# A change to a kernel

A Trainium2 kernel in raw Bass. Each change is traced through the code before it is run; then its result is given, and at the end why.

## The inputs

From the reference program:

~~~python
kernel_name = 'mk_perceiver_d2_seqx_r8_040a48'
~~~

The reference program's inputs, by name, type and shape:

~~~text
x: float32 [16, 64, 128]
ctx_1024: float32 [16, 1601, 128]
L0_xattn_wq: float32 [128, 128]
L0_xattn_bq: float32 [128]
L0_xattn_wk: float32 [128, 128]
L0_xattn_bk: float32 [128]
L0_xattn_wv: float32 [128, 128]
L0_xattn_bv: float32 [128]
L0_xattn_wo: float32 [128, 128]
L0_xattn_bo: float32 [128]
L0_attn_W_KQV: float32 [384, 128]
L0_attn_W_O: float32 [128, 128]
L0_ffn_router_w: float32 [8, 128]
L0_ffn_w1: float32 [128, 1024]
L0_ffn_w2: float32 [1024, 128]
L1_xattn_ln1_w: float32 [128]
L1_xattn_ln1_b: float32 [128]
L1_xattn_ln2_w: float32 [128]
L1_xattn_ln2_b: float32 [128]
L1_xattn_Wq: float32 [128, 1024]
L1_xattn_Wkv: float32 [128, 2048]
L1_xattn_Wo: float32 [1024, 128]
L1_attn_time_decay: float32 [16, 1]
L1_attn_time_first: float32 [16, 1]
L1_attn_time_mix: float32 [1, 1, 128]
L1_attn_Wk: float32 [128, 128]
L1_attn_Wv: float32 [128, 128]
L1_attn_Wr: float32 [128, 128]
L1_attn_Wo: float32 [128, 128]
L1_ffn_w1: float32 [128, 512]
L1_ffn_b1: float32 [512]
L1_ffn_w2: float32 [512, 128]
L1_ffn_b2: float32 [128]
~~~

## The kernel

This version passes the check below. Parts that the changes do not touch are left out, as marked.

~~~python
import math
from contextlib import ExitStack
import concourse.bass as bass
from concourse import mybir
ALU = mybir.AluOpType
ACT = mybir.ActivationFunctionType
AX_X = mybir.AxisListType.X
F32 = mybir.dt.float32
F32R = mybir.dt.float32r
U32 = mybir.dt.uint32
P = 128
D = 128
BATCH, SEQ, CTX = 16, 64, 1601
TOKENS = BATCH * SEQ
TOK_TILES = TOKENS // P
HEADS = 16
PAIRS = HEADS // 2
QUAD = 4
QUADS = PAIRS // QUAD
FULL = CTX // P
TAIL = CTX - FULL * P
BANK = 512
CHUNKS = 4
BODIES = BATCH // 2
SLOTS = 2 * PAIRS
# ... lines 26 to 48 left out
def number_jobs(jobs, n_before):
    table = {}
    for kind in ("first", "mid", "last"):
        found, n = {}, 0
        for s in range(SLOTS):
            m, slot = divmod(s, PAIRS)
# ... lines 55 to 71 left out
def attend(nc, g, lay, ctx):
# ... lines 73 to 130 left out
    def _(pool):
# ... lines 132 to 140 left out
        def body(k, kind):
            for m in range(2):
                if not (kind == "first" and m == 0):
                    make_diag(4 * k + 2 * m - 1, own.number_after(k, kind, PAIRS * m - 3, "a"))
                if not (kind == "last" and m == 1):
                    lay.pool_prepare(pool, k, kind, m)
                make_diag(4 * k + 2 * m, None if kind == "first" and m == 0 else own.number_after(k, kind, PAIRS * m + 1, "a"))
# ... lines 148 to 154 left out
        make_diag(2 * BATCH - 1, own.number_after(BODIES - 1, "last", 13, "a"))
    @block.tensor
    def _(pe):
# ... lines 158 to 174 left out
        def weigh_values(k, i, part):
            e, q = DUOS * k + i, 4 * k + i // 2
            m, u = quad_of(i // 2)
            if part == 0:
# ... lines 179 to 183 left out
            last = lay.pe_values(pe, m, i % 2, range(7 * part, 7 * part + 7))
            last.then_inc(pv_done, 1)
        def body(k, kind):
            for s in range(SLOTS):
                m, n = divmod(s, PAIRS)
                u, j = divmod(n, QUAD)
# ... lines 190 to 207 left out
                i, part = ((s - 3) // 2, 0) if s % 2 else ((s - 4) // 2, 1)
                if not (kind == "first" and i < 0):
                    weigh_values(k, i, part)
# ... lines 211 to 222 left out
        pe.wait_ge(exp_done, BATCH * PAIRS * 2)
# ... lines 224 to 232 left out
    def _(act):
# ... lines 234 to 241 left out
        def at(k, kind, s, pos):
            if (s, pos) in table[kind]:
                what, n = table[kind][s, pos]
                take(what, base(kind, k) + n, (s // PAIRS + 1) % 2, 4 * k + (s - 5) // QUAD)
# ... lines 246 to 284 left out
        take(("norm",), base("last", BODIES - 1) + len(table["last"]), 0, 2 * BATCH - 1)
    @block.vector
    def _(dve):
# ... lines 288 to 290 left out
        def low_halves(k, s, c):
# ... lines 292 to 294 left out
            if c < 3:
                part = (slice(None), slice(4 * c, 4 * c + 4), slice(P * j, P * j + P))
                last = nc.vector.tensor_tensor(p_lo[u][part], turn_ps[c % 2][:].rearrange("p (t q) -> p t q", t=4), p_hi[u][part].bitcast(F32), ALU.subtract)
            else:
                part = (slice(0, TAIL), slice(12, 14), slice(P * j, P * j + P))
                last = nc.vector.tensor_tensor(p_lo[u][part], turn_ps[1][0:TAIL, 0:2 * P].rearrange("p (t q) -> p t q", t=2),
                                               p_hi[u][part].bitcast(F32), ALU.subtract)
# ... lines 302 to 355 left out
        denominators(2 * BATCH - 1, 1)
# ... lines 357 to 359 left out
OCTETS = 2 * BATCH
# ... lines 361 to 369 left out
def job_at(n, s):
# ... lines 371 to 377 left out
    return (what, c, b) if b < BATCH else None
# ... lines 379 to 381 left out
def max_units_at(n, s):
    if n == 0 and s <= 3:
        return [("max", 1, i) for i in range(4 * s, min(4 * s + 4, UNITS))]
    octet, at = divmod(STEPS * n + s + 3, STEPS)
# ... lines 386 to 401 left out
def cross_attention_0(nc, g, dram):
# ... lines 403 to 409 left out
    with ExitStack() as ctx:
# ... lines 411 to 432 left out
        val = [sb(f"val{m}", [P, TILES_A, PAIRS, V_COLS]) for m in range(2)]
# ... lines 434 to 477 left out
        def octet_of(n):
            b, u = divmod(n, QUADS)
# ... lines 480 to 489 left out
        def _(sp):
# ... lines 491 to 495 left out
            def stack_part(b, group, i):
                part = (k_hi, k_lo, k_hi)[i]
                sp.dma_start(stack[32 * i:32 * i + 32, b % 2, group, 0:CTX].bitcast(F32), part[32 * group:32 * group + 32, :].bitcast(F32)).then_inc(stacked[group // 2], 16)
# ... lines 499 to 530 left out
            for b in range(BATCH):
                if b + 1 < BATCH:
# ... lines 533 to 550 left out
        def _(pool):
# ... lines 552 to 590 left out
            for n in range(OCTETS):
                if n % 2 == 0 and n // 2 + 2 < BATCH:
# ... lines 593 to 600 left out
        def _(pe):
# ... lines 602 to 615 left out
            def side_product(side):
# ... lines 617 to 637 left out
                elif what == "shift":
# ... lines 639 to 644 left out
            def weigh_values(t):
                n, s = divmod(t, STEPS)
# ... lines 647 to 657 left out
            def scratch_job(job):
# ... lines 659 to 671 left out
                elif what == "k":
# ... lines 673 to 681 left out
                elif what == "q":
# ... lines 683 to 753 left out
            for n in range(OCTETS):
                for s in range(STEPS):
# ... lines 756 to 760 left out
                    elif s % 2 == 0 and s:
# ... lines 762 to 769 left out
        def _(act):
# ... lines 771 to 781 left out
            def take(job):
# ... lines 783 to 788 left out
                elif what == "k":
# ... lines 790 to 793 left out
                elif what == "q":
                    act.wait_ge(q_split, GROUPS + c - 1)
                    nc.scalar.activation(q_raw[c % 2][:], scratch[0:ONES_AT], ACT.Identity, bias=bqs[:, c:c + 1], scale=SCALE).then_inc(job_taken, 1)
                else:
                    n, rows = (4, P) if c < 3 else (1, TAIL)
                    nc.scalar.activation(val[b % 2][0:rows, 4 * c:4 * c + n, :, 0:16],
                                         scratch[0:rows, 0:n * D].rearrange("p (t j r) -> p t j r", t=n, j=PAIRS), ACT.Copy).then_inc(job_taken, 1)
# ... lines 801 to 826 left out
            for c in range(CHUNKS):
                n, rows = (4, P) if c < 3 else (1, TAIL)
                act.wait_ge(first_values, c + 1)
                nc.scalar.activation(val[0][0:rows, 4 * c:4 * c + n, :, 0:16],
                                     value_bank(c)[0:rows, 0:n * D].rearrange("p (t j r) -> p t j r", t=n, j=PAIRS), ACT.Copy).then_inc(first_taken, 1)
# ... lines 832 to 845 left out
        def _(dve):
            def take_side(side):
# ... lines 848 to 867 left out
                elif what == "shift":
# ... lines 869 to 986 left out
    f.stats, f.mean_var = sb("ctx_stats", [P, FULL + 1, 6]), sb("ctx_mean_var", [P, FULL + 1, 2])
# ... lines 988 to 1006 left out
def load_fold_weights(sp, g, dram, loaded):
    sp.dma_start(g.fold_raw[:, 0:PAIRS, :], dram.L1_xattn_Wq.rearrange("d (n k) -> d n k", k=P)).then_inc(loaded, 16)
    for i in range(2):
        blocks = slice(i * PAIRS, i * PAIRS + PAIRS)
        sp.dma_start(g.fold_raw[:, PAIRS:3 * PAIRS, :][:, blocks, :],
                     dram.L1_xattn_Wkv.rearrange("d (n k) -> d n k", k=P)[:, blocks, :]).then_inc(loaded, 16)
    sp.dma_start(g.fold_raw[:, 3 * PAIRS:4 * PAIRS, :], dram.L1_xattn_Wo.rearrange("(n k) d -> k n d", k=P)).then_inc(loaded, 16)
# ... lines 1014 to 1031 left out
def rest_of_layer_0(nc, g, dram):
    SCALE = E0 ** -0.5
    LAST = TOK_TILES + 2
    HALF = EXPERTS // 2
    with ExitStack() as ctx:
# ... lines 1037 to 1052 left out
        prob_t = sb("prob_t", [P, PAIRS, P])
        rden, attn = sb("rden", [P, PAIRS, 2]), sb("attn", [P, PAIRS, 16])
# ... lines 1055 to 1062 left out
        fold_t = sb("fold_t", [P, 3 * PAIRS, P])
# ... lines 1064 to 1096 left out
        TURNED = 3 * PAIRS
        GROUPS = TURNED // 4
        f_turned, f_made = sem("f_turned"), sem("f_made")
        c_loaded, c_pads, c_half, c_stat, c_aggr, c_eps, c_next = (sem(n) for n in ("c_loaded", "c_pads", "c_half", "c_stat", "c_aggr", "c_eps", "c_next"))
# ... lines 1101 to 1103 left out
        first, LAT = g.first, FULL + 1
# ... lines 1105 to 1134 left out
        def _(pool):
# ... lines 1136 to 1190 left out
            for t in range(LAST + 1):
# ... lines 1192 to 1221 left out
                elif t == 2:
                    centred_context()
                elif t == 3:
                    weighted_context(0)
                    weighted_context(1)
                elif t == 4:
                    split_first_queries()
                    weighted_context(2)
                elif t == 5:
                    weighted_context(3)
                    high_values()
                elif t == 6:
                    low_values()
        @block.tensor
        def _(pe):
            def turn(out, rows):
                return nc.tensor.transpose(out, rows, ident)
            def queries(e, part, bank):
                for i in range(4):
                    mm = nc.tensor.matmul(bank[:, P * i:P * i + P], g.qk[:, 4 * part + i, :], lat_t[:], start=True, stop=True)
# ... lines 1242 to 1249 left out
            def project(a):
                if a:
                    pe.wait_ge(v_bd_done, a)
                for i in range(2 * QUADS):
                    u, part = divmod(i, 2)
                    mm = nc.tensor.matmul(x1_ps, g.act_t[:, u, part, P * a:P * a + P], g.wo_half[:, u, part],
# ... lines 1256 to 1263 left out
            def fold(i):
# ... lines 1265 to 1270 left out
                for n in range(2):
                    m = 2 * (i // 2) + n
                    nc.tensor.matmul(h_ps[:, i % 2, P * n:P * n + P], fold_t[half, m, :], fold_t[half, PAIRS + m, :], start=True, stop=True)
                    last = nc.tensor.matmul(h_ps[:, i % 2, 2 * P + P * n:3 * P + P * n], fold_t[half, 2 * PAIRS + m, :],
# ... lines 1275 to 1279 left out
            for t in range(LAST + 1):
# ... lines 1281 to 1298 left out
                if e is not None:
                    pe.wait_ge(lat_copied, e + 1)
                    for part in range(2):
                        if c is not None:
                            pe.wait_ge(relu_done, 2 * c + part + 1)
                        else:
                            pe.wait_ge(q_copied, 4 * e)
                        queries(e, part, h_ps[:, part])
# ... lines 1307 to 1340 left out
                if b is not None:
# ... lines 1342 to 1344 left out
                    for i in range(PAIRS):
                        if i % 4 == 0:
                            pe.wait_ge(p_copied, 2 * b + i // 4 + 1)
                        group, pair = divmod(i, 2)
# ... lines 1349 to 1351 left out
                if c is not None:
                    for i in range(EXPERTS):
                        bank, at = divmod(i, HALF)
# ... lines 1355 to 1396 left out
                if e is not None:
                    for part in range(2):
                        if c is not None:
                            pe.wait_ge(mixed, EXPERTS * c + HALF * part + HALF)
                        else:
                            pe.wait_ge(q_copied, 4 * e + part + 1)
                        queries(e, 2 + part, h_ps[:, part])
# ... lines 1404 to 1422 left out
        def _(sc_e):
            def copy(out, in_, done, **kw):
                nc.scalar.activation(out, in_, ACT.Copy, **kw).then_inc(done, 1)
            def take_queries(e, part, bank):
                sc_e.wait_ge(q_made, 4 * e + part + 1)
                copy(q_out[e % 2][:, :, 4 * part:4 * part + 4, :], bank.rearrange("p (h b q) -> p b h q", h=4, b=2), q_copied, scale=SEQ ** -0.5)
# ... lines 1429 to 1444 left out
            for t in range(LAST + 1):
# ... lines 1446 to 1474 left out
                if e is not None:
# ... lines 1476 to 1479 left out
                    for part in range(2):
                        take_queries(e, part, h_ps[:, part])
# ... lines 1482 to 1487 left out
                if c is not None:
                    for i in range(2):
                        sc_e.wait_ge(relu_done, 2 * c + i + 1)
                        part = act[:, HALF * i:HALF * i + HALF, :]
                        nc.scalar.activation(part, part, ACT.Square).then_inc(act_done, 1)
# ... lines 1493 to 1499 left out
                if e is not None:
                    for part in range(2):
                        take_queries(e, 2 + part, h_ps[:, part])
# ... lines 1503 to 1516 left out
        def _(dve):
# ... lines 1518 to 1520 left out
            def statistics(i, n, rows, gain, floor):
                nc.vector.bn_stats(stats[i][:], rows).then_inc(stat_done[i], 1)
                dve.wait_ge(stat_done[i], n + 1)
                nc.vector.bn_aggr(mean_var[i][:], stats[i][:]).then_inc(aggr_done[i], 1)
                dve.wait_ge(aggr_done[i], n + 1)
                ts(eps[i][:], mean_var[i][:, 1:2], gain, floor, ALU.mult, ALU.add).then_inc(eps_done[i], 1)
# ... lines 1527 to 1560 left out
            def input_statistics(a):
                dve.wait_ge(x1_done, a + 1)
                statistics(0, a, x1[a % 2][:], 1.0, LN_EPS)
# ... lines 1564 to 1574 left out
            for t in range(LAST + 1):
# ... lines 1576 to 1646 left out
                if b is not None:
# ... lines 1648 to 1654 left out
                    for i in range(2):
# ... lines 1656 to 1658 left out
                        tt(attn[rows].rearrange("p m (h n) -> p m h n", h=2), pv[:, :, 0:16].rearrange("p m (h n) -> p m h n", h=2),
                           rden[rows].unsqueeze(3).broadcast_to([SEQ, PAIRS, 2, E0]), ALU.mult).then_inc(attn_done, 1)
                if c is not None:
                    for i in range(EXPERTS):
                        bank, at = divmod(i, HALF)
# ... lines 1664 to 1672 left out
                    statistics(2, c, g.x_tok[:, c, :], 1.0 + LN_EPS, LN_EPS * LN_EPS)
                if b is not None:
# ... lines 1675 to 1677 left out
                    statistics(1, b, x2[b % 2][:], 1.0, LN_EPS)
# ... lines 1679 to 1701 left out
    last = GROUPS - 1
# ... lines 1703 to 1711 left out
        unmix, decay, first, tiny = sb("unmix", [P, 1]), sb("decay", [P, 1]), sb("first", [P, 1]), sb("tiny", [P, 1])
# ... lines 1713 to 2011 left out
def cross_attention_1(nc, g, dram):
# ... lines 2013 to 2020 left out
    with ExitStack() as ctx:
# ... lines 2022 to 2107 left out
        def pool_prepare(pool, k, kind, m):
            b = 2 * k + m + 1
            first = kind == "first" and m == 0
            if not first:
                pool.wait_ge(lay.own.scores_ready, (b - 1) * PAIRS * CHUNKS)
# ... lines 2113 to 2131 left out
                                               g.consts[0:rows, C_IDENT:C_IDENT + rows])
                return last
            pe.wait_ge(own.pv_taken, 4 * k)
            for h in range(HEADS):
                last = nc.tensor.matmul(own.scratch[:, 0:D], t.u_t[:, h], g.wvo[:, h, :], start=(h == 0), stop=(h == HEADS - 1))
            return last
        def pe_operands_ready(pe, k, kind, m, u):
            if u == 0 and not (kind == "first" and m == 0):
                pe.wait_ge(t.q_split, 2 * (2 * k + m))
                pe.wait_ge(lay.own.scratch_free, lay.own.number_after(k, kind, PAIRS * m - 2, "b"))
        def pe_values_ready(pe, b):
            if b:
                pe.wait_ge(t.v_split, CHUNKS * b)
        lay.pe_values_ready = pe_values_ready
        def pe_values(pe, m, u, tiles):
            for i in tiles:
                rows = lay.tiles[i][0] if i < LAT else TAIL
                out, v_hi, v_lo = lay.own.pv_ps[:, DUO * P * u:DUO * P * u + DUO * P], t.v_hi[m][0:rows, i, :], t.v_lo[m][0:rows, i, :]
                nc.tensor.matmul(out, v_lo, lay.own.p_hi[u][0:rows, i, :], start=(i == 0), stop=False)
                nc.tensor.matmul(out, v_hi, lay.own.p_hi[u][0:rows, i, :], start=False, stop=False)
                last = nc.tensor.matmul(out, v_hi, lay.own.p_lo[u][0:rows, i, :], start=False, stop=(i == LAT))
            return last
        lay.pe_start, lay.pe_job = pe_start, pe_job
        def split_diag(pool, q, rden, ident, diag_done):
            wait_apart(pool, lay.own.rden_done, q + 1, t.pool_waits)
            nc.gpsimd.tensor_copy(t.rden_hi[:], rden[:]).then_inc(t.rden_split, 1)
            pool.wait_ge(t.rden_split, 2 * q + 1)
            nc.gpsimd.tensor_tensor(t.rden_lo[:], rden[:], t.rden_hi[:].bitcast(F32), ALU.subtract).then_inc(t.rden_split, 1)
            pool.wait_ge(t.rden_split, 2 * q + 2)
            for out, part in ((t.diag_hi, t.rden_hi[:].bitcast(F32)), (t.diag_lo, t.rden_lo[:])):
                last = nc.gpsimd.tensor_tensor(out[:], ident.unsqueeze(1).broadcast_to([P, QUAD, P]),
                                               part.unsqueeze(2).broadcast_to([P, QUAD, P]), ALU.mult)
            last.then_inc(diag_done, 1)
        def pe_norm(pe, diag):
            nc.tensor.matmul(lay.own.scratch[:], t.ones_r[:], t.diag_hi[:].rearrange("p j q -> p (j q)"), start=True, stop=False)
            return nc.tensor.matmul(lay.own.scratch[:], t.ones_r[:], t.diag_lo[:].rearrange("p j q -> p (j q)"), start=False, stop=True)
        lay.pe_norm, lay.split_diag = pe_norm, split_diag
        lay.pe_operands_ready, lay.pe_values = pe_operands_ready, pe_values
        def score_passes(m, u, j):
            cols = slice(P * (QUAD * u + j), P * (QUAD * u + j) + P)
            return [(t.q_hi[m][:, cols], t.x_hi[m]), (t.q_hi[m][:, cols], t.x_lo[m]), (t.q_lo[m][:, cols], t.x_hi[m])]
        lay.score_passes = score_passes
        def act_take(act, what, m):
            if what[0] == "x_t":
                cols = quad_chunk(what[1], KEYS)
                nc.scalar.activation(t.x_hi[m][:, cols], lay.own.scratch[:, 0:cols.stop - cols.start], ACT.Copy).then_inc(lay.own.half_taken, 1)
        lay.act_start, lay.act_take = (lambda act: None), act_take
        def x_low(dve, c, b, m):
            cols = quad_chunk(c, KEYS)
            dve.wait_ge(lay.own.half_taken, CHUNKS * (b - 1) + c + 1)
            nc.vector.tensor_tensor(t.x_lo[m][:, cols], lay.own.scratch[:, 0:cols.stop - cols.start], t.x_hi[m][:, cols].bitcast(F32),
                                    ALU.subtract).then_inc(lay.own.scratch_free, 1)
        def add_output(dve, tile):
            row = g.x_tok[:, bass.ds(tile, 1), :].rearrange("p o d -> p (o d)")
            nc.vector.tensor_tensor(row, lay.own.scratch[:, 0:D], row, ALU.add).then_inc(lay.own.scratch_free, 1)
        def dve_take(dve, entry, base, k, kind, s):
            what, n = entry
            if what[0] == "x_t":
                x_low(dve, what[1], 2 * k + s // PAIRS + 1, (s // PAIRS + 1) % 2)
            elif what[0] == "out":
                dve.wait_ge(lay.own.scratch_ready, base + n + 1)
                add_output(dve, k - 1)
        def statistics(dve, b, i):
            if i == 0 and b > 1:
                dve.wait_ge(t.ctx_loaded, (b - 1) * 32)
            rows = lay.tiles[i][0]
            nc.vector.bn_stats(t.stats[0:rows, i, :], t.ctx[0:rows, i, :]).then_inc(t.stat, 1)
        def means(dve, b, tiles):
            wait_apart(dve, t.stat, (FULL + 1) * (b - 1) + tiles[-1] + 1, t.waits)
            for i in tiles:
                rows = lay.tiles[i][0]
                nc.vector.bn_aggr(t.mean_var[0:rows, i, :], t.stats[0:rows, i, :]).then_inc(t.aggr, 1)
            if tiles[-1] == FULL:
                dve.wait_ge(t.aggr, (FULL + 1) * b)
                if b > 1:
                    dve.wait_ge(t.xn_done, CHUNKS * (b - 1))
                nc.vector.tensor_scalar(t.rstd[:], t.mean_var[:, :, 1], LN_EPS, None, ALU.add).then_inc(t.eps, 1)
                nc.vector.tensor_scalar(t.shift[:], t.mean_var[:, :, 0], -1.0, None, ALU.mult).then_inc(t.eps, 1)
        def dve_start(dve):
            for v in (t.x_hi[1], t.x_lo[1]):
# ... lines 2212 to 2228 stand in the diff
            if i == 0 and not (isinstance(k, int) and k == 0):
                dve.wait_ge(own.scratch_ready, own.number_after(k, "mid" if not isinstance(k, int) else "last", 5, "a"))
            nc.vector.tensor_tensor(t.u_t[:, 8 * u:8 * u + 8, m, :], own.pv_ps[:].rearrange("p (h q) -> p h q", h=8),
                                    own.norm[:].rearrange("p (h q) -> p h q", h=8), ALU.mult).then_inc(own.pv_taken, 1)
        def dve_end(dve):
            own = lay.own
            n = own.base("last", BODIES - 1) + len(own.table["last"]) + 2
            dve.wait_ge(own.scratch_ready, n)
            add_output(dve, BODIES - 1)
        lay.dve_start, lay.dve_take, lay.dve_finish, lay.dve_extra, lay.dve_end = dve_start, dve_take, dve_finish, dve_extra, dve_end
        lay.dve_between = dve_between
        attend(nc, g, lay, ctx)
def constant_columns():
    import numpy as np
    p = np.arange(P)
    c = np.zeros((P, C_END), np.float32)
    c[:, C_IDENT:C_IDENT + P] = np.eye(P)
    r = np.arange(32)
    c[:, C_PAIRROWS:C_PAIRROWS + 32] = (p[:, None] // SEQ == r[None] // E0) & (r[None] < 2 * E0)
    c[:, C_HEADROWS:C_HEADROWS + 8] = (p[:, None] % 64) // E0 == np.arange(8)[None]
    c[:, C_CAUSAL:C_CAUSAL + SEQ] = np.where(np.arange(SEQ)[None] <= p[:, None] % SEQ, 0.0, -1e30)
    freq = (1.0 / 10000.0 ** (np.arange(0, E0, 2, dtype=np.float32) / E0)).astype(np.float32)
    angle = np.arange(SEQ, dtype=np.float32)[None] * freq[(p % E0) // 2][:, None]
    c[:, C_COS:C_COS + SEQ] = np.cos(angle)
    c[:, C_SIN:C_SIN + SEQ] = np.sin(angle) * np.where(p % 2 == 0, -1.0, 1.0)[:, None]
    c[:, C_IOTA:C_IOTA + 8] = np.arange(8)[None]
    c[:, C_SEQSTART:C_SEQSTART + SEQ + 1] = (np.arange(SEQ + 1) > 0)[None]
    c[:, C_QUADROWS:C_QUADROWS + 4] = p[:, None] % 32 // E0 == np.arange(4)[None]
    c[:, C_GROUPROWS:C_GROUPROWS + 4] = p[:, None] // 32 == np.arange(4)[None]
    c[:, C_DENROW:C_DENROW + P] = p[:, None] == p[None] // 32 * 32 + 2 * E0
    c[:, C_HALFROWS:C_HALFROWS + 2] = p[:, None] % 32 // E0 == np.arange(2)[None]
    return c
def build(nc, tensors, consts, out):
    dram = Named()
    dram.x, dram.ctx, dram.consts = tensors["x"], tensors["ctx_1024"], consts
    dram.L0_xattn_wq, dram.L0_xattn_bq, dram.L0_xattn_wk, dram.L0_xattn_bk = (
        tensors["L0_xattn_wq"], tensors["L0_xattn_bq"], tensors["L0_xattn_wk"], tensors["L0_xattn_bk"])
    dram.L0_xattn_wv, dram.L0_xattn_bv, dram.L0_xattn_wo, dram.L0_xattn_bo = (
        tensors["L0_xattn_wv"], tensors["L0_xattn_bv"], tensors["L0_xattn_wo"], tensors["L0_xattn_bo"])
    dram.L0_attn_W_KQV, dram.L0_attn_W_O = (
        tensors["L0_attn_W_KQV"], tensors["L0_attn_W_O"])
    dram.L0_ffn_router_w, dram.L0_ffn_w1, dram.L0_ffn_w2 = (
        tensors["L0_ffn_router_w"], tensors["L0_ffn_w1"], tensors["L0_ffn_w2"])
    dram.L1_xattn_ln1_w, dram.L1_xattn_ln1_b, dram.L1_xattn_ln2_w, dram.L1_xattn_ln2_b = (
        tensors["L1_xattn_ln1_w"], tensors["L1_xattn_ln1_b"], tensors["L1_xattn_ln2_w"], tensors["L1_xattn_ln2_b"])
    dram.L1_xattn_Wq, dram.L1_xattn_Wkv, dram.L1_xattn_Wo = (
        tensors["L1_xattn_Wq"], tensors["L1_xattn_Wkv"], tensors["L1_xattn_Wo"])
    dram.L1_attn_time_decay, dram.L1_attn_time_first, dram.L1_attn_time_mix, dram.L1_attn_Wk = (
        tensors["L1_attn_time_decay"], tensors["L1_attn_time_first"], tensors["L1_attn_time_mix"], tensors["L1_attn_Wk"])
    dram.L1_attn_Wv, dram.L1_attn_Wr, dram.L1_attn_Wo = (
        tensors["L1_attn_Wv"], tensors["L1_attn_Wr"], tensors["L1_attn_Wo"])
    dram.L1_ffn_w1, dram.L1_ffn_b1, dram.L1_ffn_w2, dram.L1_ffn_b2 = (
        tensors["L1_ffn_w1"], tensors["L1_ffn_b1"], tensors["L1_ffn_w2"], tensors["L1_ffn_b2"])
    dram.q1 = nc.dram_tensor("absorbed_queries", (BATCH, P, HEADS * SEQ), F32, kind="Internal").ap()
    with ExitStack() as kept:
        def sb(name, shape, dt=F32):
            return kept.enter_context(nc.sbuf_tensor(name, shape, dt))
        g = Named()
        g.x_tok = sb("x_tok", [P, TOK_TILES, D])
        g.consts = sb("consts", [P, C_END])
        with ExitStack() as until_mixed:
            with ExitStack() as layer_0:
                def sb_0(name, shape):
                    return layer_0.enter_context(nc.sbuf_tensor(name, shape, F32, side="right"))
                g.act_t = sb_0("act_t", [P, QUADS, 2, TOKENS])
                g.wo_half = sb_0("wo_half", [P, QUADS, 2, D])
                g.rest_0 = rest_0_buffers(sb_0)
                g.fold_raw = sb_0("fold_raw", [P, 4 * PAIRS, P])
                cross_attention_0(nc, g, dram)
                g.lat_rows = sb("lat_rows", [SEQ, BATCH, D])
                g.wvo = sb("wvo", [P, HEADS, D])
                g.rest_1 = rest_1_buffers(sb)
                g.first = first_batch_buffers(lambda n, shape, dt=F32: until_mixed.enter_context(nc.sbuf_tensor(n, shape, dt)))
                g.qk = sb_0("qk", [P, HEADS, D])
                rest_of_layer_0(nc, g, dram)
            cross_attention_1(nc, g, dram)
        rest_of_layer_1(nc, g, dram, out)
_OUT = ((BATCH, SEQ, D), "float32")
def kernel(**inputs):
    import numpy as _np
# ... lines 2309 to 2324 left out
~~~

## The check

Each version is built for the chip and then run in the instruction-level simulator with its race detector on. The run must end, and the outputs must be finite and agree with the reference within bounds. A version can fail by a data race, a semaphore race, a deadlock, NaN or inf, wrong values, a read of memory that it has not written, or a refusal by the build. The simulator fills memory that was never written with NaN and refuses most reads of bytes that still belong to an earlier tile.

## Change 1, to the kernel above

~~~diff
--- before.py
+++ after.py
@@ -2212,17 +2212,27 @@
                 nc.vector.memset(v[:, KEYS:KEYS + 1].bitcast(U32), 0).then_inc(t.pads_set, 1)
             for v in (t.v_hi[1], t.v_lo[1]):
                 nc.vector.memset(v[SEQ:TAIL, LAT, :].bitcast(U32), 0).then_inc(t.pads_set, 1)
+            for i in range(4):
+                statistics(dve, 1, i)
+            means(dve, 1, list(range(4)))
+        def statistics_at(k, kind, s):
+            m, n = divmod(s, PAIRS)
+            b = 2 * k + m + 1
+            if n == PAIRS - 1:
+                parts = [(b + 1, 0)]
+            elif n == 0:
+                parts = [(b, 1)]
+            else:
+                parts = [(b, 2)] if n == 1 else []
+            return [(b, part) for b, part in parts if b < BATCH]
         def dve_between(dve, k, kind, s, c):
-            m, n = divmod(s, PAIRS)
-            if n < 3 and not (kind == "last" and m == 1):
-                statistics(dve, 2 * k + m + 1, 4 * n + c)
+            for b, part in statistics_at(k, kind, s):
+                statistics(dve, b, 4 * part + c)
         def dve_extra(dve, k, kind, s):
-            m, n = divmod(s, PAIRS)
-            if n < 3 and not (kind == "last" and m == 1):
-                b = 2 * k + m + 1
-                for i in range(4 * n + 3, 4 * n + 4 + n // 2):
+            for b, part in statistics_at(k, kind, s):
+                for i in range(4 * part + 3, 4 * part + 4 + part // 2):
                     statistics(dve, b, i)
-                means(dve, b, list(range(4 * n, 4 * n + 4 + n // 2)))
+                means(dve, b, list(range(4 * part, 4 * part + 4 + part // 2)))
         def dve_finish(dve, q, i, k):
             own = lay.own
             m, u = i // QUADS % 2, i % QUADS
~~~

### Trace

1. The diff, hunk by hunk.
   - `dve_start` gains `statistics(dve, 1, i)` for i = 0..3 and `means(dve, 1, [0, 1, 2, 3])`. It touches `t.ctx`, `t.stats`, `t.mean_var`, `t.stat`, `t.aggr`.
   - The new `statistics_at` maps slot to (batch, part): n = 7 gives (b+1, 0), n = 0 gives (b, 1), n = 1 gives (b, 2), filtered by `b < BATCH`.
   - `dve_between` takes tile `4 * part + c` from that map.
   - `dve_extra` takes the closing tiles and calls `means` from the same map, touching `t.rstd`, `t.shift` and `t.eps` on part 2.

2. Coverage of batches and tiles. First body, k = 0: s=0 gives (1,1), s=1 (1,2), s=7 (2,0), s=8 (2,1), s=9 (2,2), s=15 (3,0). Middle body, k = 3: s=0 has b = 7 and gives (7,1), s=1 (7,2), s=7 (8,0), s=8 and s=9 (8,1), (8,2), s=15 (9,0). The last middle body, k = 6, ends with (15,0). Last body, k = 7: s=0 and s=1 give (15,1), (15,2). s=7 asks for 16 and is dropped, s=8 and s=9 have b = 16 and are dropped, and s=15 asks for 17. Every batch 1..15 gets parts 0, 1, 2 once and in order.

3. Tiles within a part. With c = 0..2 from `dve_between`, part 0 gives 0, 1, 2 and `range(3, 4)`; part 1 gives 4, 5, 6 and `range(7, 8)`; part 2 gives 8, 9, 10 and `range(11, 13)`. That is 13 = FULL + 1. The call site with its range of c is left out, but the old arithmetic `4 * n + c` with `range(4 * n + 3, ...)` had the same shape.

4. Semaphore counts. Does `means` still wait for the right number? Batch 1 in `dve_start`: `t.stat` reaches 4 and the wait is 13*0 + 3 + 1 = 4. Batch 1 part 1 waits 8, part 2 waits 13. Batch 2 part 0 waits 13 + 4 = 17, reached after its four tiles. Batch 15 part 2 waits 182 + 13 = 195 = 15 * 13. `t.aggr` is waited at 13 * b before any aggregate of b+1 is issued. The totals of stat, aggr and eps are unchanged, so these counts agree.

5. Is `b < BATCH` usable when k is a loop value? The printed code tests `isinstance(k, int)`. `statistics` already evaluates `if i == 0 and b > 1` and `means` evaluates `if b > 1` on the same kind of expression, also with k of the middle loop, and both need the true branch. The new comparison has the same form. Its true value on the middle trips is also correct: b+1 is at most 15 at k = 6. The filter must drop entries only at k = 7, where b is a plain int. No refusal follows from the printed lines.

6. Who fills `t.ctx` for batch 1 before `dve_start` reads it? `statistics` waits only for b > 1, with `(b - 1) * 32`: batch 2 waits 32, so the first 32 increments of `ctx_loaded` belong to batch 2. Batch 1's bytes therefore do not come under this semaphore. `dve_start` is printed from its `def` to the insertion and holds only pad memsets, so no wait for batch 1 stands there. The former first read, at slot 0, had no explicit wait either. `c_next` in `rest_of_layer_0` is consistent with a load in the earlier phase, but its DMA lines are left out. What remains is the chance that slot 0's waits ordered the read indirectly; nothing printed shows such a chain.

7. Overwriting `t.stats` early. At s=7 of body 0 `bn_stats` of batch 2 writes `t.stats[:, 0]`, read by batch 1's `bn_aggr`. At slot 1, `means` waited `t.aggr` >= 13, so those reads had completed. For batch 3 at s=15 the corresponding wait is 26, at s=9. This write-after-read is closed by a completion count.

8. Overwriting `t.mean_var` early. Part 0 of b+1 writes columns 0..3, which batch b's two `tensor_scalar` read for rstd and shift. In between stands `dve.wait_ge(t.ctx_loaded, b * 32)`. The loading lines are left out, but a load of b+1 must follow the normalising of b, which consumes the values those two operations produce. Any Pool read of batch b's figures before `xn_done` is covered by the same chain.

9. `t.rstd` and `t.shift` are now written one slot earlier, at n = 1. Does Pool still read the previous values? The line `dve.wait_ge(t.xn_done, CHUNKS * (b - 1))` stays in front: batch 2 waits 4, batch 15 waits 56. The reader is finished whatever the slot.

10. Can the wait at n = 7 close a cycle? At s=7 of body 0, DVE waits `ctx_loaded` >= 32. The load needs Pool's preparation of batch 1, which needs batch 1's eps, issued at s=1. For a middle octet with m = 1, k = 3, b = 8: DVE waits 8 * 32 = 256 for batch 9 at s=15. Pool must first do `make_diag(13, number_after(k, kind, 5, "a"))`, whose job belongs to slot 5, then `pool_prepare`, which waits `scores_ready` >= 7 * 32 = 224, the scores of batches 0..6. The current octet is batch 7, so that count lies behind.

11. Other inputs of that preparation. Value products of the preceding octet: `i, part = ((s - 3) // 2, 0) if s % 2 else ((s - 4) // 2, 1)` gives i = -1 at s=1 (part 0) and s=2 (part 1), so PE leaves the old value buffer by slot 2. DVE must supply denominators and `pv_taken` for that quad; `take` uses `(s - 5) // QUAD`, placing quad -1 at slots 1..4. These all come before slot 7 in DVE's stream. If the load also needed the `x_t` jobs, `pe_operands_ready` waits for number_after slot `PAIRS * m - 2`, that is n = 6, and the jobs that this wait counts too precede n = 7.

12. Could SP stand behind something later? Its loop in this phase is left out. The required producers named in steps 10 and 11 are all earlier than n = 7. No backward edge is seen.

13. Semaphore race on `ctx_loaded`: can batch b+2's DMA increments meet the wait for b+1? That load follows preparation of b+1, which needs its eps, after the wait at part 0. The dedicated count cannot run ahead. The Trainium skill's DMA page asks for the full increment, and the wait is on a multiple of 32.

14. Operands and memory: the `bn_stats`, `bn_aggr` and `tensor_scalar` forms are unchanged, and no buffer grows.

15. Weighing. Counts, coverage, reuse of `stats` and `mean_var`, and the blocking chain all close. The riskiest new access is batch 1's read of `t.ctx` in `dve_start`; `(b - 1) * 32`, with no wait for b = 1, indicates it was filled before the phase. Second is the wait at n = 7, closed by the Pool inputs lying at n = 6 or before. The forecast is that the version passes, with residual doubt on the left-out SP lines.

Verdict before the run: it passes the check (chance of passing: 84 in 100).

### Result

The version passed the check. It also gave the right result on a Trainium2 chip.

## Why change 1 passed

A near version failed with a data race:

~~~text
RaceCondition: Single-core race (core 0)
READ(ctx_stats) without proper synchronization with prior op WRITE(ctx_stats) which is DVE instruction #1053, but this READ is only synchronized with DVE instructions through #1052.
Prior Instruction I-21558 : DVE BNStats out=[dt.float32@ctx_stats_set+12:[[78, 128], [1, 6]]] in=[dt.float32@ctx_rows_set+256:[[1664, 128], [1, 128]]]  update:S[c_stat]++1
Current Instruction I-21565 : DVE BNStatsAggregate out=[dt.float32@ctx_mean_var_set+4:[[26, 128], [1, 2]]] in=[dt.float32@ctx_stats_set+12:[[78, 128], [1, 6]]]  update:S[c_aggr]++1
~~~

From that version to this one:

~~~diff
--- before.py
+++ after.py
@@ -2213,4 +2213,7 @@
             for v in (t.v_hi[1], t.v_lo[1]):
                 nc.vector.memset(v[SEQ:TAIL, LAT, :].bitcast(U32), 0).then_inc(t.pads_set, 1)
+            for i in range(4):
+                statistics(dve, 1, i)
+            means(dve, 1, list(range(4)))
         def statistics_at(k, kind, s):
             m, n = divmod(s, PAIRS)
@@ -2219,5 +2222,5 @@
                 parts = [(b + 1, 0)]
             elif n == 0:
-                parts = ([(b, 0)] if kind == "first" and m == 0 else []) + [(b, 1)]
+                parts = [(b, 1)]
             else:
                 parts = [(b, 2)] if n == 1 else []
~~~

The easy place to break is `means`: `wait_apart(dve, t.stat, (FULL + 1) * (b - 1) + tiles[-1] + 1, t.waits)` waits for a count, so it covers tiles 0..3 only if they are the first increments of their batch. This version keeps one part per slot and puts batch 1's part 0 alone in `dve_start`: `for i in range(4):` then `means(dve, 1, list(range(4)))`. Four increments meet the wait for 4.

The near version returned `[(b, 0)]` plus `[(b, 1)]` at the first slot. Assuming c runs over 0..2, as in the old arithmetic, `for b, part in statistics_at(k, kind, s): statistics(dve, b, 4 * part + c)` issued tiles 0, 4, 1, 5, 2, 6, then 3. A wait for 4 covers 0, 4, 1, 5.

The message names this pair: stats offset 12 at 6 per tile is tile 2, rows offset 256 at 128 per tile is tile 2, `ctx_mean_var_set+4` at 2 per tile is tile 2. Its BNStats is the fifth, #1053, and the read is ordered only through #1052.

The rule comes from the code and the message. The Vector page agrees that DRAIN does not order a same-engine read after write.

The trace in hindsight. The forecast was right. Steps 2 to 4 decided it: parts once and in order, tiles ascending within a part, and `t.stat` at 4, 8, 13, 17 and 195 when waited for. They close the real risk by numbers, but do not say that interleaving two parts in one slot would defeat the count, and step 15 ranked the `t.ctx` read riskiest instead. Step 3 rested on the left-out range of c; steps 6, 8, 10, 11 and 12 rested partly on left-out loading lines. The pass settles step 5's doubt about the comparison, step 6's ordering doubt in the simulator's detector, and the deadlock doubt of steps 10 to 12 for these runs. The near version on a chip: not run.

To carry over. When per-tile work is moved between slots and its reader waits on a shared running count, list the increments in issue order and check that the waited count includes every tile read, especially where two parts share one slot.
